# A change to a kernel

A Trainium2 kernel in raw Bass. Each change is traced through the code before it is run; then its result is given, and at the end why.

## The inputs

From the reference program:

~~~python
kernel_name = 'mk_flamingo_gated_d1_seqx_r8_b4b61e'
~~~

The reference program's inputs, by name, type and shape:

~~~text
x: float32 [16, 128, 128]
ctx_2048: float32 [16, 128, 256]
mask_BxS2_fk1: float32 [16, 128]
g_xattn: float32 [1]
g_ffn: float32 [1]
L0_xattn_W_src: float32 [256, 256]
L0_xattn_b_src: float32 [256]
L0_xattn_W_tgt: float32 [128, 128]
L0_xattn_b_tgt: float32 [128]
L0_xattn_W_out: float32 [128, 256]
L0_xattn_b_out: float32 [128]
L0_ffn_w1: float32 [8, 352, 128]
L0_ffn_w2: float32 [8, 128, 352]
L0_ffn_w3: float32 [8, 352, 128]
L0_ffn_new_w1: float32 [1, 352, 128]
L0_ffn_new_w2: float32 [1, 128, 352]
L0_ffn_new_w3: float32 [1, 352, 128]
L0_ffn_gate_weight: float32 [8, 128]
L0_ffn_new_gate_weight: float32 [1, 128]
L0_ffn_gate_bias: float32 [1]
~~~

## The kernel

This version passes the check below. Parts that the changes do not touch are left out, as marked.

~~~python
from contextlib import ExitStack
import concourse.bass as bass
from concourse import mybir
ALU = mybir.AluOpType
ACT = mybir.ActivationFunctionType
AX = mybir.AxisListType
F32 = mybir.dt.float32
BF16 = mybir.dt.bfloat16
I32 = mybir.dt.int32
F32R = mybir.dt.float32r
P = 128
NB = 16
D = 128
FC = 2
H, HD = 8, 16
HP = 32
UN = 4
NG = NB // UN
GT = UN * P
NE, HID = 9, 352
CH = [0, 128, 224]
NC = len(CH)
# ... lines 23 to 29 stand in the diff
C_ID, C_WEIGHT = D, D + 1
CAP = NB * P + P
EARLY = (TR, TR)
TILES = EARLY + (NT - sum(EARLY),)
PACK, SHIFT = TR // 2, NE
NOWHERE = 1 << 20
SCALE = HD ** -0.5
MASKED = -1.0e30
LN_EPS = 1e-5
TOP_EPS = 1e-20
KNEE = 8.0
FLOOR = -88.72
STRETCH = 1024.0
SWITCH = 3
FIRST = {"ident": P, "head_rows": HH, "gates": 2, "b_key": 1, "b_qry": 1, "b_val": D}
CONSTS = {"mask_t": NB, "b_res": D, "rows_below": P, "experts": NE, "first_rows": NE, "first_ids": 2 * UN, "nowhere": 1, "gate_b": NE, "rows_of": P, "blocks": NB}
ROW_CONSTS = {"first_tiles": NE, "experts_upto": NE * NE, "tiles": NT, "digits": NT}
ROUNDER = 1.5 * 2.0 ** 23
NCTX, WARM = 3, 24
def build(nc, x, ctxT, mask, first, consts, row_consts, w_srcT, w_tgtT, w_outT, w13T, w2T, gateT, x_rows, y_rows, out):
    with ExitStack() as ctx:
        def sb(name, shape, dt=F32):
            return ctx.enter_context(nc.sbuf_tensor(name, shape, dt))
        def ps(name, shape):
            return ctx.enter_context(nc.psum_tensor(name, shape, F32))
        def sem(name):
            return ctx.enter_context(nc.semaphore(name))
# ... lines 57 to 65 left out
        w_src = sb("w_src", [P, FC, 2 * D])
        w_tgt = sb("w_tgt", [P, D])
        w_out, w_outg = sb("w_out", [P, 2, D]), sb("w_outg", [P, 2, D])
        b_key, b_qry, b_val = part["b_key"], part["b_qry"], part["b_val"]
        b_res, b_resg, mask_t = part["b_res"], sb("b_resg", [P, D]), part["mask_t"]
        bias_b = sb("bias_b", [P, NB * P], BF16)
        share = sb("share", [P, P], BF16)
        minus_half, minus_one, spare = sb("minus_half", [P, UN]), sb("minus_one", [P, UN]), sb("spare", [P, 3 * D], BF16)
        xs = sb("xs", [P, NB, D])
# ... lines 75 to 78 left out
        vals, factors = sb("vals", [P, NB, H, HD + 1]), sb("factors", [P, NB, HD + 1])
# ... lines 80 to 83 left out
        rden, upd, ulT = sb("rden", [P, 2, H]), sb("upd", [P, 2, D]), sb("ulT", [P, 2, 2, P])
        st2, mv2, ve2, rs2 = sb("st2", [P, 2, 6]), sb("mv2", [P, 2, 2]), sb("ve2", [P, 2]), sb("rs2", [P, 2])
        gate_w, gate_bb = sb("gate_w", [P, NE]), part["gate_b"]
        GZ = UN * NE
        z, logits, sigs = sb("z", [P, GZ]), sb("logits", [P, GZ + 1]), sb("sigs", [P, GZ + 1])
        over = sb("over", [P, GZ])
        key = sb("key", [P, UN, NE])
        top, top_at = sb("top", [P, UN, 8]), sb("top_at", [P, UN, 8], mybir.dt.uint32)
        choices, chosen_of = sb("choices", [P, 2, UN, NE]), sb("chosen_of", [P, 2, UN, NE])
        slots_of = sb("slots_of", [P, 2, UN, NE])
        both = sb("both", [P, UN, NE], BF16)
        total, sel_sig = sb("total", [P, UN]), sb("sel_sig", [P, 2, UN])
        placed = sb("placed", [P, 2, UN + 1, NE])
        rows_below, ones = sb("rows_below", [P, P], BF16), sb("ones", [P, P], BF16)
        slot_f, slot = sb("slot_f", [P, 2, UN]), sb("slot", [P, 2, 2, UN], I32)
        stage = sb("stage", [P, 2, 2, UN, RW])
        in_tiles, tile_count, tiles_of = sb("in_tiles", [1, NE]), sb("tile_count", [1, NE]), sb("tiles_of", [1, NE])
        upto, end, jump = sb("upto", [1, NE, NE]), sb("end", [1, NE]), sb("jump", [1, NE])
        reach, step_of, used = sb("reach", [1, NE + 1]), sb("step_of", [1, NE]), sb("used", [1, NE + 1])
        jumped, row_f, row_of = sb("jumped", [1, NT, NE]), sb("row_f", [1, NT]), sb("row_of", [1, NT], I32)
        passed, expert_f = sb("passed", [1, NT, NE]), sb("expert_f", [1, NT])
# ... lines 105 to 116 stand in the diff
        token, apart = sb("token", [P, SUMMED]), sb("apart", [P, SUMMED, NB])
        w13_high, w13_low = sb("w13_high", [P, NE, 2, HID], F32R), sb("w13_low", [P, NE, 2, HID], F32R)
        with ExitStack() as projections:
            mask_b, ctx_r, xn1, xn1T, kT = (projections.enter_context(nc.sbuf_tensor(n, shape, F32)) for n, shape in (
                ("mask_b", [P, NB * P]), ("ctx_r", [P, NCTX, FC, GT]), ("xn1", [P, 2, UN, D]), ("xn1T", [P, 2, GT]), ("kT", [P, 2, GT])))
        w2 = sb("w2", [P, NE, NC, D])
        score_ps = ps("score_ps", [P, 2, H, P])
        pt_ps = ps("pt_ps", [P, 2, UN, P])
        ps_a, ps_b = ps("ps_a", [P, GT]), ps("ps_b", [P, GT])
        bank = [score_ps[:, i // 2, UN * (i % 2):UN * (i % 2) + UN, :] for i in range(4)]
        bank += [pt_ps[:, 0, :, :], pt_ps[:, 1, :, :]]
        bank = [b.rearrange("p a t -> p (a t)") for b in bank] + [ps_a[:, :], ps_b[:, :]]
        ld_src, ld_first, ld_rest, ld_tgt, ld_out, ld_gate, ld_row = (sem(n) for n in (
            "ld_src", "ld_first", "ld_rest", "ld_tgt", "ld_out", "ld_gate", "ld_row"))
        ones_set = sem("ones_set")
        ld_x = [sem(f"ld_x{n}") for n in range(NG)]
        ld_ctx, ld_msk = [sem(f"ld_ctx{n}") for n in range(NG)], [sem(f"ld_msk{n}") for n in range(NG)]
        ld_w2, st_pad = sem("ld_w2"), sem("st_pad")
        ld_w13 = [sem(f"ld_w13_{n}") for n in range(NE // 3)]
        st_rows = [sem(f"st_rows{n}") for n in range(UN)]
        ld_tile = [sem(f"ld_tile{n}") for n in range(TR)]
        st_last = [sem(f"st_last{n}") for n in range(UN)]
        st_y = [sem(f"st_y{n}") for n in range(TR)]
        ld_y = [sem(f"ld_y{n}") for n in range(len(PARTS))]
        x2_stored, x2_back, st_out = sem("x2_stored"), sem("x2_back"), sem("st_out")
        dve_chain, act_chain, pool_set, table_chain = sem("dve_chain"), sem("act_chain"), sem("pool_set"), sem("table_chain")
        scaled_w = sem("scaled_w")
        stats1, var1, rstd1, ln1 = sem("stats1"), sem("var1"), sem("rstd1"), sem("ln1")
        scale1 = sem("scale1")
        xn1_turned, xn1_copied = sem("xn1_turned"), sem("xn1_copied")
        v_mm, k_mm, q_mm, r_mm = sem("v_mm"), sem("k_mm"), sem("q_mm"), sem("r_mm")
        v_done, k_done, q_done, r_done = sem("v_done"), sem("k_done"), sem("q_done"), sem("r_done")
        kh_pool, kh_dve, kh_act, res_done, bias_set = sem("kh_pool"), sem("kh_dve"), sem("kh_act"), sem("res_done"), sem("bias_set")
        v_set, scores, lessened, prob = (sem(n) for n in ("v_set", "scores", "lessened", "prob"))
        pt_a, pt_b, pt_copied, pv, o_copied = sem("pt_a"), sem("pt_b"), sem("pt_copied"), sem("pv"), sem("o_copied")
        o_turned, rdened, normed, ul_turned, ul_copied = (sem(n) for n in ("o_turned", "rdened", "normed", "ul_turned", "ul_copied"))
        o_mm, x2_done, eps_added, var2, rstd2, ln2 = (sem(n) for n in (
            "o_mm", "x2_done", "eps_added", "var2", "rstd2", "ln2"))
        lg_mm, lg_kept, lg_ready, sig_exp, route_chain = (sem(n) for n in (
            "lg_mm", "lg_kept", "lg_ready", "sig_exp", "route_chain"))
        spaced = sem("spaced")
        ids_cast, ids_copied, kept, w_high, w_low = sem("ids_cast"), sem("ids_copied"), sem("kept"), sem("w_high"), sem("w_low")
        pad_set, chosen, ranked, ranks_kept, weighed, label_set, rows_known, table_set = (sem(n) for n in (
            "pad_set", "chosen", "ranked", "ranks_kept", "weighed", "label_set", "rows_known", "table_set"))
        x_turned, x_high, x_low, h1_mm, h3_mm, silu_done, hid_done = (sem(n) for n in (
            "x_turned", "x_high", "x_low", "h1_mm", "h3_mm", "silu_done", "hid_done"))
        hid_turned, hid_copied, y_mm, y_done, y_added = (sem(n) for n in ("hid_turned", "hid_copied", "y_mm", "y_done", "y_added"))
        last_copied, st_zero, token_known, row_chosen, summed, last_out, last_added = sem("last_copied"), sem("st_zero"), sem("token_known"), sem("row_chosen"), sem("summed"), sem("last_out"), sem("last_added")
# ... lines 165 to 175 left out
        def tile_turns(step, between):
            for k in range(NT + 3):
                step(k, k % TR, k // TR)
                between(k)
        def has(k, lag):
            return 0 <= k - lag < NT
        def sum_bank(u):
            return bank[(2, 3, 6, 7)[u]]
        def in_switch(k):
            return k == SWITCH
        def is_last(t):
            return t == NT - 1
        @block.sync
        def _(sp):
            def load_x(n):
                sp.dma_start(xs[:, n * UN:(n + 1) * UN, :], x[:, n * UN:(n + 1) * UN, :]).then_inc(ld_x[n], 16)
            def load_ctx(j):
                cols = slice(j * GT, (j + 1) * GT)
                sp.dma_start(ctx_r[:, j % NCTX, :, :], ctxT[:, :, cols]).then_inc(ld_ctx[j], 16)
            def load_mask(j):
                cols = slice(j * GT, (j + 1) * GT)
                sp.dma_start(mask_b[:, cols], mask[cols].partition_broadcast(P)).then_inc(ld_msk[j], 16)
            def load_w13(n):
                sp.dma_start(w13_low[:, 3 * n:3 * n + 3].bitcast(F32), w13T[3 * n:3 * n + 3].rearrange("e p a b -> p e a b")).then_inc(ld_w13[n], 16)
            sp.dma_start(w_src[:], w_srcT).then_inc(ld_src, 16)
            load_ctx(0)
            sp.dma_start(w_tgt[:], w_tgtT).then_inc(ld_tgt, 16)
# ... lines 203 to 208 left out
            sp.dma_start(gate_w[:], gateT).then_inc(ld_gate, 16)
            load_w13(0)
            load_x(3)
            sp.wait_ge(r_mm, 2 + NG - NCTX)
# ... lines 213 to 216 left out
            sp.dma_start(row_cst[:], row_consts).then_inc(ld_row, 16)
            sp.wait_ge(pad_set, 2)
            sp.dma_start(x_rows[NE * CAP:NE * CAP + P], pads[:, 0, :]).then_inc(st_pad, 16)
            sp.dma_start(x_rows[0:NE * CAP].rearrange("(p n r) w -> p n (r w)", p=P, r=NE),
                         pads[:].rearrange("p r w -> p (r w)").unsqueeze(1).to_broadcast([P, CAP // P, NE * RW])).then_inc(st_pad, 16)
            sp.wait_ge(scores, 2 * UN + 1)
            sp.dma_start(w2[:], w2T.rearrange("e p a b -> p e a b")).then_inc(ld_w2, 16)
            sp.dma_start(y_rows.rearrange("(p n) d -> p n d", p=P), pads[:, 0:1, 0:D].to_broadcast([P, 2 * NB, D])).then_inc(st_zero, 16)
            out_tok = out.rearrange("b t d -> (b t) d").rearrange("(p n) d -> p n d", p=P)
            AHEAD = 4
            for n in range(len(EARLY)):
                if n == 1:
                    sp.wait_ge(x2_done, NB * 2 - 1)
                    sp.dma_start(out.rearrange("b t d -> t b d"), xs[:]).then_inc(x2_stored, 16)
                sp.wait_ge(rows_known, n + 1)
                rows = [sp.value_load(row_of[0:1, n * TR + r:n * TR + r + 1], min_val=0, max_val=NE * CAP) for r in range(AHEAD)]
                for p in range(UN):
                    sp.wait_ge(st_rows[p], (NG - len(EARLY) + n) * 32)
                for r in range(TR):
                    if n >= 1:
                        sp.wait_ge(ids_cast, (n - 1) * TR + r + 1)
                        sp.wait_ge(y_done, (n - 1) * TR + r + 1)
                    row = rows[r] if r < AHEAD else sp.value_load(row_of[0:1, n * TR + r:n * TR + r + 1], min_val=0, max_val=NE * CAP)
                    sp.dma_start(xg[:, r, :], x_rows[bass.ds(row, P), :]).then_inc(ld_tile[r], 16)
            sp.wait_ge(rows_known, len(TILES))
            for p in range(UN):
                sp.wait_ge(st_last[p], 32)
            for t in range(sum(EARLY), NT):
                sp.wait_ge(ids_cast, t + 1 - TR)
                sp.wait_ge(y_done, t + 1 - TR)
                row = sp.value_load(row_of[0:1, t:t + 1], min_val=0, max_val=NE * CAP)
                sp.dma_start(xg[:, t % TR, :], x_rows[bass.ds(row, P), :]).then_inc(ld_tile[t % TR], 16)
            sp.wait_ge(x2_stored, 16)
            sp.wait_ge(ln2, NB)
            sp.dma_start(xs[:], out_tok).then_inc(x2_back, 16)
            for r in range(TR):
                sp.wait_ge(st_y[r], (NT // TR - (1 if r >= TR - SUMMED else 0)) * 16)
            y_tok = y_rows.rearrange("(p n c) d -> p n c d", p=P, c=2)
            sp.wait_ge(x2_back, 16)
            for g, here in enumerate(PARTS):
                sp.dma_start(ys[:, here, :, :], y_tok[:, here, :, :]).then_inc(ld_y[g], 16)
            for g, here in enumerate(PARTS):
                sp.wait_ge(y_added, 2 * g + 2)
                sp.dma_start(out_tok[:, here, :], xs[:, here, :]).then_inc(st_out, 16)
            sp.wait_ge(st_out, 16 * len(PARTS))
        @block.scalar
        def _(act):
            act.dma_start(xs[:, 0:UN, :], x[:, 0:UN, :]).then_inc(ld_x[0], 16)
            act.dma_start(fst[:], first).then_inc(ld_first, 16)
            act.dma_start(w_out[:], w_outT).then_inc(ld_out, 16)
            act.dma_start(xs[:, UN:2 * UN, :], x[:, UN:2 * UN, :]).then_inc(ld_x[1], 16)
            act.dma_start(cst[:], consts).then_inc(ld_rest, 16)
            def norm(j):
                act.wait_ge(rstd1, j + 1)
                if j >= 2:
                    act.wait_ge(xn1_turned, j - 1)
                for b in range(UN):
                    at = j * UN + b
                    last = nc.scalar.activation(xn1[:, j % 2, b, :], xs[:, at, :], ACT.Identity, scale=rs1[:, at:at + 1], bias=off1[:, at:at + 1])
                last.then_inc(ln1, 1)
            def high(e):
# ... lines 278 to 280 left out
            def scale_out():
# ... lines 282 to 284 left out
                nc.scalar.activation(w_outg[:], w_out[:], ACT.Copy, scale=tgates[:, 0:1]).then_inc(scaled_w, 1)
            def scale_bias():
                act.wait_ge(ld_rest, 16)
                nc.scalar.activation(b_resg[:], b_res[:], ACT.Copy, scale=tgates[:, 0:1]).then_inc(scaled_w, 1)
            act.wait_ge(ld_first, 16)
            for j in range(NG):
# ... lines 291 to 298 left out
                for h in range(KH_DVE, HH):
                    last = nc.scalar.activation(kheads[:, h, j * GT:(j + 1) * GT], kT[:, j % 2, :], ACT.Copy,
                                                scale=head_rows[:, h:h + 1])
# ... lines 302 to 339 left out
            def sigmoid_exps(g):
# ... lines 341 to 343 left out
                nc.scalar.activation(sigs[:], logits[:], ACT.Exp, scale=-1.0).then_inc(sig_exp, 1)
# ... lines 345 to 347 left out
                    act.wait_ge(o_mm, min(k - 3, NB))
                low, high = 0 if on(k, 2) else 1, 2 if on(k, 3) else 1
                nc.scalar.copy(ulT[:, k % 2, low:high, :], ps_b[:, low * P:high * P].rearrange("p (a t) -> p a t", a=high - low)).then_inc(ul_copied, 1)
            turns(step)
            nc.scalar.preload_act_table(ACT.Silu)
            turned_back(NB + 1)
            def tile(k, r, i):
                if has(k, 0) and not in_switch(k):
                    act.wait_ge(x_turned, k + 1)
                    if k >= 2:
                        act.wait_ge(h3_mm, k - 1)
                    nc.scalar.copy(xg_high[:, r % 2, :], bank[6][:, 0:P]).then_inc(x_high, 1)
                if has(k, 1):
                    t, q = k - 1, (r - 1) % 2
                    act.wait_ge(h1_mm, t + 1)
                    if t >= 2:
                        act.wait_ge(hid_done, t - 1)
                    nc.scalar.activation(gated[:, q, :], bank[q][:, 0:HID], ACT.Silu).then_inc(silu_done, 1)
                if k == SWITCH - 1:
                    turned_back(NB + 2)
                if has(k, 3) and not in_switch(k):
# ... lines 369 to 377 stand in the diff
                    if t >= 2:
                        act.wait_ge(y_mm, t - 1)
                    nc.scalar.copy(hidT[:, q, :, :], bank[4][:, 0:NC * P].rearrange("p (c t) -> p c t", c=NC)).then_inc(hid_copied, 1)
            def between(k):
                if k == SWITCH - 1:
                    nc.scalar.preload_act_table(ACT.Exp)
                    sigmoid_exps(NG - 1)
                    nc.scalar.preload_act_table(ACT.Silu)
            tile_turns(tile, between)
            for u in range(BY_PE[0]):
                act.wait_ge(summed, u + 1)
                nc.scalar.copy(chosen_rows[:, 0, u * UN:(u + 1) * UN, :], sum_bank(u).rearrange("p (b d) -> p b d", b=UN)).then_inc(last_out, 1)
        @block.gpsimd
        def _(pool):
            nc.gpsimd.memset(ones[:], 1.0).then_inc(ones_set, 1)
            nc.gpsimd.memset(minus_half[:], -0.5)
            nc.gpsimd.memset(minus_one[:], -1.0)
            nc.gpsimd.memset(share[:], 1.0 / RH)
            nc.gpsimd.memset(zero[:], 0)
            nc.gpsimd.memset(vals[:, :, :, HD:HD + 1], 1.0)
            nc.gpsimd.memset(pads[:], 0.0).then_inc(pad_set, 1)
# ... lines 399 to 401 left out
            def rstd(j):
                here = slice(j * UN, (j + 1) * UN)
                pool.wait_ge(var1, j + 1)
                nc.gpsimd.tensor_tensor(rs1[:, here], ve1[:, here], minus_half[:], ALU.pow).then_inc(scale1, 1)
                nc.gpsimd.tensor_tensor(less1[:, here], mv1[:, here, 0], minus_one[:], ALU.mult).then_inc(scale1, 1)
                pool.wait_ge(scale1, 2 * j + 2)
                nc.gpsimd.tensor_tensor(off1[:, here], less1[:, here], rs1[:, here], ALU.mult).then_inc(rstd1, 1)
# ... lines 409 to 411 left out
            nc.gpsimd.tensor_copy(pads[:, :, C_ID], part["nowhere"].to_broadcast([P, NE])).then_inc(pad_set, 1)
            rstd(1)
            pool.wait_ge(scaled_w, 2)
            for j in range(NG):
# ... lines 416 to 423 left out
                here = xs[:, j * UN:(j + 1) * UN, :]
                nc.gpsimd.tensor_tensor(here, here, b_resg[:].unsqueeze(1).to_broadcast([P, UN, D]), ALU.add).then_inc(res_done, 1)
            def step(k, r, i):
                if on(k, 0):
                    if after(k, UN):
                        pool.wait_ge(pv, k - UN + 1)
                    nc.gpsimd.tensor_tensor(v_cur[:, r, :, 0:HD + 1], vals[:, k, :, :], factors[:, k:k + 1, :].to_broadcast([P, H, HD + 1]), ALU.mult).then_inc(v_set, 1)
# ... lines 431 to 440 left out
            def keep(b):
                par, place = b // UN % 2, b % UN
                pool.wait_ge(ln2, b + 1)
                nc.gpsimd.tensor_copy(stage[:, par, 1, place, 0:D], stage[:, par, 0, place, 0:D]).then_inc(kept, 1)
            def rstd2_of(b):
                q = b % 2
                pool.wait_ge(var2, b + 1)
                nc.gpsimd.tensor_scalar(ve2[:, q:q + 1], mv2[:, q, 1:2], LN_EPS, None, ALU.add).then_inc(eps_added, 1)
# ... lines 449 to 455 left out
                spaces[0] += 1
                pool.wait_ge(spaced, spaces[0])
            def short_space():
                third = spaces[0] % 3
                if spaces[0] >= 3:
                    pool.wait_ge(spaced, spaces[0] - 2)
                nc.gpsimd.memset(spare[:, third * D:(third + 1) * D], 0.0).then_inc(spaced, 1)
                spaces[0] += 1
            def scatter(g, p, copies=(0, 1)):
                par = g % 2
                pool.wait_ge(label_set, g + 1)
                if g == 0 and p == 0:
                    pool.wait_ge(st_pad, 2 * 16)
                pool.wait_ge(kept, g * UN + p + 1)
                for c in copies:
                    pool.indirect_dma_start(x_rows[:, :], bass.IndirectOffsetOnAxis(ap=slot[:, par, c, p:p + 1], axis=0), stage[:, par, c, p, :], None,
                                            bounds_check=last_slot, oob_is_err=False).then_inc(st_rows[p] if g < NG - 1 else st_last[p], 16)
            pool.wait_ge(v_done, NG + 1)
            pool.wait_ge(q_done, NG + 1)
            pool.wait_ge(bias_set, 2)
            last_slot = pool.to_reg(NE * CAP - 1)
# ... lines 477 to 491 stand in the diff
            keep(NB - 2)
            rstd2_of(NB - 1)
            scatter(NG - 2, 1)
            scatter(NG - 2, 2)
            keep(NB - 1)
            scatter(NG - 2, 3)
            for k in range(NT - SUMMED):
                tile(k, k % TR)
                if k == 1:
                    for p in range(UN):
                        scatter(NG - 1, p)
            pool.wait_ge(x2_back, 16)
            for u in range(BY_PE[0]):
                here = slice(u * UN, (u + 1) * UN)
                pool.wait_ge(last_out, u + 1)
                nc.gpsimd.tensor_tensor(xs[:, here, :], xs[:, here, :], chosen_rows[:, 0, here, :], ALU.add).then_inc(last_added, 1)
        @block.vector
        def _(dve):
            links = [0]
            def link(ins):
                links[0] += 1
                ins.then_inc(dve_chain, 1)
# ... lines 514 to 518 left out
            def stats(j):
# ... lines 520 to 526 left out
                here = slice(j * UN, (j + 1) * UN)
                nc.vector.tensor_scalar(ve1[:, here], mv1[:, here, 1], LN_EPS, None, ALU.add).then_inc(var1, 1)
# ... lines 529 to 531 left out
            def from_consts():
# ... lines 533 to 539 left out
                nc.vector.memset(experts_packed[:, NT // PACK:], 0)
# ... lines 541 to 550 left out
            for j in range(NG):
                r, here, cols = j % 2, slice(j * UN, (j + 1) * UN), slice(j * GT, (j + 1) * GT)
                dve.wait_ge(v_mm, j + 1)
                nc.vector.tensor_tensor(vals[:, here, :, 0:HD], bank[0].rearrange("p (b h d) -> p b h d", b=UN, h=H),
                                        b_val[:].rearrange("p (h d) -> p h d", h=H).unsqueeze(1).to_broadcast([P, UN, H, HD]), ALU.add).then_inc(v_done, 1)
# ... lines 556 to 561 left out
                nc.vector.scalar_tensor_tensor(kT[:, r, :], bank[1], b_key[:, 0:1], mask_b[:, cols], ALU.add, ALU.mult).then_inc(k_done, 1)
                dve.wait_ge(q_mm, j + 1)
                nc.vector.scalar_tensor_tensor(qT[:, cols], bank[2], b_qry[:, 0:1], mask_b[:, cols], ALU.add, ALU.mult).then_inc(q_done, 1)
# ... lines 565 to 572 left out
                nc.vector.tensor_tensor(xs[:, here, :], bank[3].rearrange("p (b d) -> p b d", b=UN), xs[:, here, :], ALU.add).then_inc(r_done, 1)
# ... lines 574 to 578 left out
            LINKS = {"clamp": 1, "keys": 4, "choose": 3, "weigh": 4, "place": 2}
# ... lines 580 to 590 left out
            def add_one(g):
                route_links.clear()
                dve.wait_ge(sig_exp, g + 1)
                route_link(g, "keys", nc.vector.tensor_scalar(sigs[:], sigs[:], 1.0, None, ALU.add))
                route_link(g, "keys", nc.vector.reciprocal(sigs[:], sigs[:]))
            def above_knee(g):
# ... lines 597 to 599 left out
                route_link(g, "keys", nc.vector.scalar_tensor_tensor(flat_key, over[:], STRETCH, flat_key, ALU.mult, ALU.add))
# ... lines 601 to 612 left out
            def mark_top(g):
# ... lines 614 to 619 left out
                nc.vector.tensor_tensor(both[:], choices[:, 0, :, :], choices[:, 1, :, :], ALU.add).then_inc(chosen, 1)
# ... lines 621 to 626 left out
            def weigh(g):
# ... lines 628 to 630 left out
                route_link(g, "weigh", nc.vector.tensor_reduce(sel_sig[:], chosen_of[:], AX.X, ALU.add))
                route_link(g, "weigh", nc.vector.scalar_tensor_tensor(total[:], sel_sig[:, 0, :], TOP_EPS, sel_sig[:, 1, :], ALU.add, ALU.add))
# ... lines 633 to 636 left out
                nc.vector.scalar_tensor_tensor(stage[:, g % 2, :, :, C_WEIGHT], sel_sig[:], tgates[:, 1:2], total[:].unsqueeze(1).to_broadcast([P, 2, UN]),
                                               ALU.mult, ALU.mult).then_inc(weighed, 1)
                nc.vector.tensor_scalar(stage[:, g % 2, :, :, C_ID], part["first_ids"].rearrange("p (c b) -> p c b", c=2), 2.0 * UN * P * g, None, ALU.add)
                assert route_links["weigh"] == LINKS["weigh"]
            def place_rows(g):
# ... lines 642 to 644 left out
                route_link(g, "place", nc.vector.tensor_tensor(flat_slots, flat_choices, of_choices(ranked_row), ALU.mult))
                route_link(g, "place", nc.vector.tensor_reduce(slot_f[:], slots_of[:], AX.X, ALU.add))
                assert route_links["place"] == LINKS["place"]
            def label_rows(g):
                nc.vector.tensor_copy(slot[:, g % 2], slot_f[:]).then_inc(label_set, 1)
            def maxima(k, r, half):
                here = slice(half * UN, (half + 1) * UN)
                dve.wait_ge(scores, 2 * k + half + 1)
                nc.vector.tensor_reduce(less[:, r % 2, here], score_ps[:, r % 2, here, :], AX.X, ALU.max, negate=True).then_inc(lessened, 1)
# ... lines 654 to 662 left out
            def norm2(b):
                q, par, place = b % 2, b // UN % 2, b % UN
                dve.wait_ge(rstd2, b + 1)
                if b >= 2 * UN:
                    dve.wait_ge(st_rows[place], (b // UN - 1) * 32)
                nc.vector.scalar_tensor_tensor(stage[:, par, 0, place, 0:D], xs[:, b, :], mv2[:, q, 0:1], rs2[:, q:q + 1].to_broadcast([P, D]),
                                               ALU.subtract, ALU.mult).then_inc(ln2, 1)
            def logits_of(g):
                dve.wait_ge(lg_mm, g * UN + UN)
                nc.vector.tensor_tensor(z[:].rearrange("p (b e) -> p b e", b=UN), ps_b[:, 3 * P:3 * P + GZ].rearrange("p (b e) -> p b e", b=UN),
                                        gate_bb[:].unsqueeze(1).to_broadcast([P, UN, NE]), ALU.add).then_inc(lg_kept, 1)
            def keep_ranks(g):
                dve.wait_ge(ranked, g + 1)
                nc.vector.tensor_tensor(placed[:, g % 2], ps_b[:, 3 * P + GZ:3 * P + 2 * GZ + NE].rearrange("p (b e) -> p b e", e=NE),
                                        placed[:, (g + 1) % 2, UN:UN + 1, :].to_broadcast([P, UN + 1, NE]), ALU.add).then_inc(ranks_kept, 1)
            def second(b):
# ... lines 679 to 682 left out
                nc.vector.tensor_tensor(xs[:, b, :], ps_b[:, 2 * P:3 * P], xs[:, b, :], ALU.add).then_inc(x2_done, 1)
# ... lines 684 to 732 left out
            def count_tiles(n):
# ... lines 734 to 737 left out
                table_link(nc.vector.tensor_scalar(in_tiles[:], rows, spare, 1.0 / P, ALU.add, ALU.mult))
                table_link(nc.vector.scalar_tensor_tensor(tile_count[:], in_tiles[:], ROUNDER, part["first_tiles"][0:1], ALU.add, ALU.subtract))
                table_link(nc.vector.tensor_tensor(tiles_of[:], tile_count[:], used[:, 0:NE], ALU.subtract))
            def pass_tiles(n):
# ... lines 742 to 744 left out
                table_link(nc.vector.tensor_reduce(end[:], upto[:], AX.X, ALU.add))
                nc.vector.scalar_tensor_tensor(jump[:], used[:, 1:NE + 1], float(CAP // P), tile_count[:], ALU.add, ALU.subtract)
                table_link(nc.vector.tensor_tensor(passed[:, first], part["tiles"][0:1, first].unsqueeze(2).to_broadcast(by_expert),
                                                   end[:].unsqueeze(1).to_broadcast(by_expert), ALU.is_ge))
            def table_rows(n):
# ... lines 750 to 753 left out
                nc.vector.tensor_reduce(expert_f[:, first], passed[:, first], AX.X, ALU.add)
                table_link(nc.vector.tensor_reduce(row_f[:, first], jumped[:, first], AX.X, ALU.add))
                nc.vector.scalar_tensor_tensor(digits[:, first], expert_f[:, first], NE - 1.0, part["digits"][0:1, first], ALU.min, ALU.mult)
                table_link(nc.vector.scalar_tensor_tensor(row_f[:, first], row_f[:, first], used[:, 0:1], part["tiles"][0:1, first], ALU.add, ALU.add))
                nc.vector.tensor_scalar(row_of[:, at:at + tiles], row_f[:, first], float(NE * CAP // P), float(P), ALU.min, ALU.mult).then_inc(rows_known, 1)
                table_link(nc.vector.tensor_reduce(packed_f[:, packs], digits[:, first].rearrange("p (n d) -> p n d", d=PACK), AX.X, ALU.add))
                nc.vector.tensor_copy(experts_packed[:, packs], packed_f[:, packs]).then_inc(table_set, 1)
            def table_used(n):
                tiles, first, by_expert = table_span(n)
                table_link(nc.vector.tensor_scalar(reach[:, 1:NE + 1], end[:], float(tiles), None, ALU.min))
                if n:
                    table_link(nc.vector.tensor_tensor(step_of[:], reach[:, 1:NE + 1], reach[:, 0:NE], ALU.subtract))
                    table_link(nc.vector.tensor_tensor(used[:, 0:NE], used[:, 0:NE], step_of[:], ALU.add))
                else:
                    table_link(nc.vector.tensor_tensor(used[:, 0:NE], reach[:, 1:NE + 1], reach[:, 0:NE], ALU.subtract))
            turns(step)
            unturn(NB - 1, 1)
            norm2(NB - 2)
            table_used(0)
            table_counts(1)
            def tokens_of_last():
                for t in range(NT - SUMMED, NT):
                    dve.wait_ge(ld_tile[t % TR], (t // TR + 1) * 16)
                nc.vector.tensor_scalar(token[:], xg[:, TR - SUMMED:TR, C_ID], 0.5, -0.25, ALU.mult, ALU.add).then_inc(token_known, 1)
                dve.wait_ge(token_known, 1)
                nc.vector.tensor_scalar(token[:], token[:], ROUNDER, ROUNDER, ALU.add, ALU.subtract).then_inc(token_known, 1)
                dve.wait_ge(token_known, 2)
                nc.vector.tensor_tensor(apart[:], token[:].unsqueeze(2).to_broadcast([P, SUMMED, NB]), part["blocks"].unsqueeze(1).to_broadcast([P, SUMMED, NB]),
                                        ALU.subtract).then_inc(token_known, 1)
                dve.wait_ge(token_known, 3)
            def choose_rows(u, n):
                here = slice(u * UN, (u + 1) * UN)
                nc.vector.tensor_tensor(chosen_rows[:, n, here], part["rows_of"].unsqueeze(1).to_broadcast([P, UN, P]),
# ... lines 787 to 795 stand in the diff
                nc.vector.tensor_copy(xg_high[:, r % 2, :], bank[6][:, 0:P]).then_inc(x_high, 1)
            def result_in_switch(t):
                dve.wait_ge(y_mm, t + 1)
                nc.vector.tensor_scalar(yt[:, t, :], bank[5][:, 0:D], xg[:, t, C_WEIGHT:C_WEIGHT + 1], None, ALU.mult).then_inc(y_done, 1)
            def turned_in_switch(t):
                dve.wait_ge(hid_turned, t + 1)
                nc.vector.tensor_copy(hidT[:, t % 2, :, :], bank[4][:, 0:NC * P].rearrange("p (c t) -> p c t", c=NC)).then_inc(hid_copied, 1)
            def within(k):
                if k == SWITCH:
                    table_rows(1)
                    result_in_switch(k - 3)
                    turned_in_switch(k - 2)
                    add_one(NG - 1)
                if k == 4:
                    above_knee(NG - 1)
                if k == 5:
                    mark_top(NG - 1)
                if k == 6:
                    keep_ranks(NG - 1)
                    place_rows(NG - 1)
                    label_rows(NG - 1)
                if k == 9:
                    table_rows(2)
            def tile(k, r, i):
                if in_switch(k):
                    high_in_switch(k, r)
                if has(k, 0):
# ... lines 823 to 825 left out
                    nc.vector.tensor_tensor(xg_low[:, r % 2, :], bank[6][:, 0:P], xg_high[:, r % 2, :].bitcast(F32), ALU.subtract).then_inc(x_low, 1)
                within(k)
                if has(k, 1):
# ... lines 829 to 833 left out
                    nc.vector.tensor_tensor(hid[:, q, :], gated[:, q, :], bank[2 + q][:, 0:HID], ALU.mult).then_inc(hid_done, 1)
                if has(k, 3):
                    t, place = k - 3, (r - 3) % TR
                    turn = i if r >= 3 else i - 1
                    if t < NT - SUMMED:
                        cast_ids(t, place, turn)
                if is_last(k - 1):
                    tokens_of_last()
                    dve.wait_ge(hid_turned, NT)
                    dve.wait_ge(y_mm, NT - 2)
                    nc.vector.tensor_copy(hidT[:, (NT - 1) % 2, :, :], bank[0][:, 0:NC * P].rearrange("p (c t) -> p c t", c=NC)).then_inc(last_copied, 1)
# ... lines 845 to 863 left out
            for u in range(NB // UN):
                for n in range(SUMMED):
                    choose_rows(u, n)
            for g, here in enumerate(PARTS):
                u = here.start // UN
                if u in BY_PE:
                    dve.wait_ge(summed, u + 1)
                    base = sum_bank(u)[:, here.start % UN * D:((here.stop - 1) % UN + 1) * D].rearrange("p (b d) -> p b d", d=D)
                else:
                    dve.wait_ge(last_added, u + 1)
                    base = xs[:, here, :]
                dve.wait_ge(ld_y[g], 16)
                nc.vector.tensor_tensor(xs[:, here, :], base, ys[:, here, 0, :], ALU.add).then_inc(y_added, 1)
                dve.wait_ge(y_added, 2 * g + 1)
                nc.vector.tensor_tensor(xs[:, here, :], xs[:, here, :], ys[:, here, 1, :], ALU.add).then_inc(y_added, 1)
                dve.wait_ge(y_added, 2 * g + 2)
        @block.tensor
        def _(pe):
            pe.wait_ge(ones_set, 1)
            for n in range(WARM):
                nc.tensor.matmul(bank[5], ones[:], ones[:].unsqueeze(1).to_broadcast([P, UN, P]), start=True, stop=True)
            pe.wait_ge(ld_src, 16)
            def values(j):
                here = j % NCTX
                pe.wait_ge(ld_ctx[j], 16)
                pe.wait_ge(v_done, j + 1)
                for b in range(UN):
                    for f in range(FC):
                        last = nc.tensor.matmul(bank[0][:, b * P:(b + 1) * P], ctx_r[:, here, f, b * P:(b + 1) * P], w_src[:, f, D:2 * D],
                                                start=(f == 0), stop=(f == FC - 1))
                last.then_inc(v_mm, 1)
            def keys(j):
                pe.wait_ge(k_done, j + 1)
                for f in range(FC):
                    last = nc.tensor.matmul(bank[1], w_src[:, f, 0:D], ctx_r[:, j % NCTX, f, :], start=(f == 0), stop=(f == FC - 1))
# ... lines 899 to 907 left out
            def queries_and_rest(j):
# ... lines 909 to 913 left out
                nc.tensor.matmul(bank[2], w_tgt[:], xn1T[:, r, :], start=True, stop=True).then_inc(q_mm, 1)
                pe.wait_ge(scaled_w, 1)
                pe.wait_ge(r_done, j + 1)
                for b in range(UN):
                    last = nc.tensor.matmul(bank[3][:, b * P:(b + 1) * P], xn1T[:, r, b * P:(b + 1) * P], w_outg[:, 0, :], start=True, stop=True)
# ... lines 919 to 940 left out
            def step(k, r, i):
# ... lines 942 to 971 left out
                if on(k, 1):
                    b, q, place = k - 1, (r - 1) % 2, (r - 1) % UN
# ... lines 974 to 976 left out
                    for h in range(H):
                        pe.wait_ge(pt_copied, b * 2 + 1 + h // UN) if h % UN == 0 else None
                        row = HP * (h % UN)
                        last = nc.tensor.matmul(ps_a[row:row + HP, (h // UN) * P:(h // UN + 1) * P], v_cur[:, place, h, :], probsT[:, q, h, :],
# ... lines 981 to 993 left out
            def keep_busy(free_bank, times):
                for n in range(times):
                    nc.tensor.matmul(bank[free_bank], ones[:], ones[:].unsqueeze(1).to_broadcast([P, UN, P]), start=True, stop=True)
# ... lines 997 to 1005 left out
            def turn_rows(k):
# ... lines 1007 to 1013 left out
                if on(k, 3):
# ... lines 1015 to 1018 left out
                    last = nc.tensor.transpose(ps_b[:, P:2 * P], stage[:, b // UN % 2, 0, b % UN, 0:D], ident)
# ... lines 1020 to 1042 left out
            def unpack_next(i, n):
                if i * TR + n * PACK < NT:
                    pe.reg_load(late if n % 2 else early, experts_packed[0:1, bass.ds(i * 2 + n, 1)])
            def expert_of(t):
                if t not in unpacked:
                    pack = pe.snap(early if t % TR < PACK else late, min_val=0, max_val=SHIFT ** PACK - 1)
                    unpacked[t] = pe.snap(pack // SHIFT ** (t % PACK) % SHIFT)
                return unpacked[t]
            def hidden(dst, q, e, a):
                def of(w):
                    return w[:, bass.ds(e, 1), a, :].rearrange("p o h -> p (o h)")
                nc.tensor.matmul(dst[:, 0:HID], xg_low[:, q, :], of(w13_high), start=True, stop=False)
                nc.tensor.matmul(dst[:, 0:HID], xg_high[:, q, :], of(w13_low), start=False, stop=False)
                return nc.tensor.matmul(dst[:, 0:HID], xg_high[:, q, :], of(w13_high), start=False, stop=True)
            unpack_next(0, 0)
            def tile(k, r, i):
                if has(k, 0):
# ... lines 1060 to 1062 left out
                    nc.tensor.transpose(bank[6][:, 0:P], xg[:, r, 0:D], ident).then_inc(x_turned, 1)
                if in_switch(k):
                    gate_and_out(NB + 2)
                if has(k, 1):
# ... lines 1067 to 1071 left out
                    hidden(bank[q], q, e, 0).then_inc(h1_mm, 1)
                    hidden(bank[2 + q], q, e, 1).then_inc(h3_mm, 1)
                if has(k, 0):
                    if r % PACK == PACK - 1:
                        if r == TR - 1 and i < len(EARLY):
# ... lines 1077 to 1081 left out
                if has(k, 3):
                    t3, q3 = k - 3, (r - 3) % 2
                    e3 = expert_of(k - 3)
                    into = bank[5]
                    if is_last(t3):
                        pe.wait_ge(last_copied, 1)
                        into = bank[1]
                    else:
                        pe.wait_ge(hid_copied, t3 + 1)
                        if t3 >= 1:
                            pe.wait_ge(y_done, t3)
                    for c in range(NC):
                        last = nc.tensor.matmul(into[:, 0:D], hidT[:, q3, c, :], w2[:, bass.ds(e3, 1), c, :].rearrange("p o d -> p (o d)"),
                                                start=(c == 0), stop=(c == NC - 1))
                    last.then_inc(y_mm, 1)
                if has(k, 2) and not is_last(k - 2):
# ... lines 1098 to 1101 left out
                    for c, c0 in enumerate(CH):
                        last = nc.tensor.transpose(bank[4][:, c * P:(c + 1) * P], hid[:, q2, c0:c0 + P], ident)
                    last.then_inc(hid_turned, 1)
                if is_last(k - 1):
                    pe.wait_ge(hid_done, NT)
                    for c, c0 in enumerate(CH):
                        last = nc.tensor.transpose(bank[0][:, c * P:(c + 1) * P], hid[:, (NT - 1) % 2, c0:c0 + P], ident)
                    last.then_inc(hid_turned, 1)
            def between(k):
                if k == 0:
                    gate_and_out(NB + 1)
                if k == 5:
                    rank(NG - 1)
            tile_turns(tile, between)
            pe.wait_ge(ranks_kept, NG)
            pe.wait_ge(hid_done, NT)
            pe.wait_ge(y_done, NT)
            for u in range(NB // UN):
                if u == BY_PE[0]:
                    pe.wait_ge(x2_back, 16)
                pe.wait_ge(row_chosen, SUMMED * (u + 1))
                for b in range(UN):
                    here = sum_bank(u)[:, b * D:(b + 1) * D]
# ... lines 1125 to 1131 stand in the diff
           L0_ffn_gate_weight, L0_ffn_new_gate_weight, L0_ffn_gate_bias):
    import numpy as np
    import concourse.bacc as bacc
    from concourse.bass_utils import run_bass_kernel_spmd
    def split(a):
        return a.reshape(-1, P, a.shape[1]).transpose(1, 0, 2)
    ew1 = np.concatenate([L0_ffn_w1, L0_ffn_new_w1], axis=0)
    ew2 = np.concatenate([L0_ffn_w2, L0_ffn_new_w2], axis=0)
    ew3 = np.concatenate([L0_ffn_w3, L0_ffn_new_w3], axis=0)
    w2_rows = np.zeros((NE, NC * P, D), np.float32)
    w2_rows[:, :2 * P] = ew2.transpose(0, 2, 1)[:, :2 * P]
    w2_rows[:, NC * P + 2 * P - HID:] = ew2.transpose(0, 2, 1)[:, 2 * P:]
    parts = {
        "ident": np.eye(P),
        "head_rows": (np.arange(P)[:, None] // HD % HH == np.arange(HH)) * SCALE,
        "experts": np.arange(NE),
        "first_tiles": ROUNDER + np.arange(NE) * (CAP // P),
        "experts_upto": (np.arange(NE)[None, :] <= np.arange(NE)[:, None]).reshape(-1),
        "tiles": np.arange(NT),
        "first_rows": np.arange(NE) * CAP,
        "first_ids": (np.arange(UN) * 2 * P + np.arange(2)[:, None]).reshape(1, -1) + np.arange(P)[:, None] * 2,
# ... lines 1153 to 1156 left out
        "b_key": np.asarray(L0_xattn_b_src)[0:D, None],
        "b_qry": np.asarray(L0_xattn_b_tgt)[:, None],
        "b_val": np.asarray(L0_xattn_b_src)[D:2 * D],
# ... lines 1160 to 1162 left out
        "digits": np.tile(float(SHIFT) ** np.arange(PACK), NT // PACK),
        "rows_below": np.arange(P)[:, None] < np.arange(P)[None, :],
    }
    first, consts = (np.concatenate([np.broadcast_to(parts[n], (P, w)) for n, w in widths.items()], axis=1).astype(np.float32)
                     for widths in (FIRST, CONSTS))
    row_consts = np.concatenate([parts[n] for n in ROW_CONSTS]).astype(np.float32).reshape(1, -1)
    arrays = {
# ... lines 1170 to 1178 left out
        "w13T": np.stack([ew1.transpose(0, 2, 1), ew3.transpose(0, 2, 1)], axis=2),
        "w2T": w2_rows.reshape(NE, NC, P, D).transpose(0, 2, 1, 3),
        "gateT": np.concatenate([L0_ffn_gate_weight, L0_ffn_new_gate_weight], axis=0).T,
# ... lines 1182 to 1185 left out
    out = nc.dram_tensor("out_0", (NB, P, D), F32, kind="ExternalOutput").ap()
    x_rows = nc.dram_tensor("x_rows", (NE * CAP + P, RW), F32).ap()
    y_rows = nc.dram_tensor("y_rows", (2 * NB * P, D), F32).ap()
    build(nc, *args, x_rows, y_rows, out)
    r = run_bass_kernel_spmd(nc, [arrays], core_ids=[0])
    return r.results[0]["out_0"]
~~~

## The check

Each version is built for the chip and then run in the instruction-level simulator with its race detector on. The run must end, and the outputs must be finite and agree with the reference within bounds. A version can fail by a data race, a semaphore race, a deadlock, NaN or inf, wrong values, a read of memory that it has not written, or a refusal by the build. The simulator fills memory that was never written with NaN and refuses most reads of bytes that still belong to an earlier tile.

## Change 1, to the kernel above

~~~diff
--- before.py
+++ after.py
@@ -23,7 +23,7 @@
 KH_POOL, KH_DVE = 1, 2
 HH, RH = H // 2, P // 2
 NT = 2 * NB + NE - 1
-TR = 8
+TR, YR = 8, 16
 PARTS = [slice(0, 4), slice(4, 8), slice(8, 12), slice(12, 14), slice(14, 16)]
 RW = D + 2
 SUMMED, BY_PE = 2, (1, 2, 3)
@@ -105,12 +105,12 @@
         digits, packed_f = sb("digits", [1, NT]), sb("packed_f", [1, NT // PACK])
         experts_packed = sb("experts_packed", [1, NT // PACK + 1], I32)
         pads = sb("pads", [P, NE, RW])
-        ids_in = sb("ids_in", [P, TR], I32)
-        xg, xg_high, xg_low, ids, zero = sb("xg", [P, TR, RW]), sb("xg_high", [P, 2, P], F32R), sb("xg_low", [P, 2, P], F32R), sb("ids", [P, TR], I32), sb("zero", [P, 1], I32)
+        ids_in = sb("ids_in", [P, YR], I32)
+        xg, xg_high, xg_low, ids, zero = sb("xg", [P, TR, RW]), sb("xg_high", [P, 2, P], F32R), sb("xg_low", [P, 2, P], F32R), sb("ids", [P, YR], I32), sb("zero", [P, 1], I32)
         flat = [t[:].rearrange("p a h t -> p (a h t)") for t in (probs, probsT)]
         gated, hid = (flat[0][:, i * 2 * HID:(i + 1) * 2 * HID].rearrange("p (r h) -> p r h", r=2) for i in range(2))
         hidT = flat[1][:, 0:2 * NC * P].rearrange("p (r c t) -> p r c t", r=2, c=NC)
-        yt = flat[1][:, 2 * NC * P:2 * NC * P + TR * D].rearrange("p (r d) -> p r d", r=TR)
+        yt = vals[:].rearrange("p b h d -> p (b h d)")[:, 0:YR * D].rearrange("p (r d) -> p r d", r=YR)
         kheads = sb("kheads", [P, HH, NB * P])
         ys = kheads[:].rearrange("p h t -> p (h t)")[:, 0:2 * NB * D].rearrange("p (b c d) -> p b c d", b=NB, c=2)
         chosen_rows = kheads[:].rearrange("p h t -> p (h t)")[:, 2 * NB * D:(2 + SUMMED) * NB * P].rearrange("p (s b t) -> p s b t", s=SUMMED, b=NB)
@@ -369,9 +369,9 @@
                     t, place = k - 3, (r - 3) % TR
                     turn = i if r >= 3 else i - 1
                     act.wait_ge(y_mm, t + 1)
-                    if t >= TR:
-                        act.wait_ge(st_y[place], turn * 16)
-                    nc.scalar.activation(yt[:, place, :], bank[1 if is_last(t) else 5][:, 0:D], ACT.Copy, scale=xg[:, place, C_WEIGHT:C_WEIGHT + 1]).then_inc(y_done, 1)
+                    if t >= YR:
+                        act.wait_ge(st_y[place], (turn + 1 - YR // TR) * 16)
+                    nc.scalar.activation(yt[:, t % YR, :], bank[1 if is_last(t) else 5][:, 0:D], ACT.Copy, scale=xg[:, place, C_WEIGHT:C_WEIGHT + 1]).then_inc(y_done, 1)
                 if has(k, 2) and not is_last(k - 2) and not in_switch(k):
                     t, q = k - 2, r % 2
                     act.wait_ge(hid_turned, t + 1)
@@ -477,15 +477,18 @@
             turns(step)
             last_row = pool.to_reg(2 * NB * P - 1)
             def tile(k, r):
+                s = k % YR
                 pool.wait_ge(ids_cast, k + 1)
-                nc.gpsimd.tensor_tensor(ids[:, r:r + 1], ids_in[:, r:r + 1], zero[:], ALU.add).then_inc(ids_copied, 1)
+                if k >= YR:
+                    pool.wait_ge(st_y[r], (k // TR + 1 - YR // TR) * 16)
+                nc.gpsimd.tensor_tensor(ids[:, s:s + 1], ids_in[:, s:s + 1], zero[:], ALU.add).then_inc(ids_copied, 1)
                 pool.wait_ge(ids_copied, k + 1)
                 if k == 0:
                     pool.wait_ge(st_zero, 16)
                 if k < 3 * TR:
                     short_space()
                 pool.wait_ge(y_done, k + 1)
-                pool.indirect_dma_start(y_rows[:, :], bass.IndirectOffsetOnAxis(ap=ids[:, r:r + 1], axis=0), yt[:, r, :], None,
+                pool.indirect_dma_start(y_rows[:, :], bass.IndirectOffsetOnAxis(ap=ids[:, s:s + 1], axis=0), yt[:, s, :], None,
                                         bounds_check=last_row, oob_is_err=False).then_inc(st_y[r], 16)
             rstd2_of(NB - 2)
             scatter(NG - 2, 0)
@@ -787,9 +790,9 @@
                                         apart[:, n, here].unsqueeze(2).to_broadcast([P, UN, P]), ALU.is_equal).then_inc(row_chosen, 1)
             def cast_ids(t, place, turn):
                 dve.wait_ge(ld_tile[place], turn * 16 + 16)
-                if t >= TR:
-                    dve.wait_ge(st_y[place], turn * 16)
-                nc.vector.tensor_copy(ids_in[:, place:place + 1], xg[:, place, C_ID:C_ID + 1]).then_inc(ids_cast, 1)
+                if t >= YR:
+                    dve.wait_ge(ids_copied, t + 1 - YR)
+                nc.vector.tensor_copy(ids_in[:, t % YR:t % YR + 1], xg[:, place, C_ID:C_ID + 1]).then_inc(ids_cast, 1)
             def high_in_switch(k, r):
                 dve.wait_ge(x_turned, k + 1)
                 dve.wait_ge(h3_mm, k - 1)
@@ -1125,7 +1128,7 @@
                     if u in BY_PE:
                         nc.tensor.matmul(here, ident, xs[:, u * UN + b, :], start=True, stop=False)
                     for n in range(SUMMED):
-                        last = nc.tensor.matmul(here, chosen_rows[:, n, u * UN + b, :], yt[:, TR - SUMMED + n, :], start=(n == 0 and u not in BY_PE), stop=(n == SUMMED - 1))
+                        last = nc.tensor.matmul(here, chosen_rows[:, n, u * UN + b, :], yt[:, (NT - SUMMED + n) % YR, :], start=(n == 0 and u not in BY_PE), stop=(n == SUMMED - 1))
                 last.then_inc(summed, 1)
 def kernel(x, ctx_2048, mask_BxS2_fk1, g_xattn, g_ffn, L0_xattn_W_src, L0_xattn_b_src, L0_xattn_W_tgt, L0_xattn_b_tgt,
            L0_xattn_W_out, L0_xattn_b_out, L0_ffn_w1, L0_ffn_w2, L0_ffn_w3, L0_ffn_new_w1, L0_ffn_new_w2, L0_ffn_new_w3,
~~~

### Trace

1. The diff, hunk by hunk.
- Constants: `YR = 16` is new and `TR` stays 8.
- Buffers: `ids_in` and `ids` grow from 8 to 16 columns. `yt` leaves `flat[1]` (probsT) for the first `YR * D` floats of `vals`, with 16 slots.
- Scalar: the `st_y[place]` wait starts at t = 16 with value `(turn + 1 - YR // TR) * 16`. The slot becomes `t % YR`.
- Pool `tile`: slot `s = k % YR`. A wait on `st_y[r]` is added from k = 16. The scatter reads `ids[:, s]` and `yt[:, s]` and still increments `st_y[r]`, r = k % 8.
- Vector `cast_ids`: the `st_y[place]` wait from t = 8 goes. A wait on `ids_copied` from t = 16 replaces it, and the slot is `t % YR`.
- Tensor: the last matmuls read `yt[:, (NT - SUMMED + n) % YR]`.

2. Sizes. NT = 2*16 + 9 - 1 = 40. `vals` holds 16*8*17 = 2176 floats per partition and `yt` needs 16*128 = 2048, so it fits. The two id buffers grow by 32 bytes each. All are F32 or I32 as before, so operand dtypes do not change: the matmul takes F32 `yt`, and ScalarE and VectorE write SBUF.

3. Does the new home of `yt` meet live `vals`? The printed readers of `vals` are Pool's `tensor_tensor(v_cur[:, r, :, 0:HD + 1], vals[:, k, :, :], ...)`, the last at k = 15, with `v_set`. The first `yt` write is `result_in_switch(0)` on Vector at k = 3, behind `dve.wait_ge(y_mm, t + 1)`. PE raises `y_mm` after the pv matmuls of block 15, which read `v_cur`. PE's wait on `v_set` falls in left-out lines (974 to 976), but `v_cur` is its operand there. ScalarE's first `yt` write, t = 1, sits behind `y_mm` >= 2. Nothing printed points to an overlap.

4. Slots of the last tiles. t = 38 and 39 give 38 % 16 = 6 and 39 % 16 = 7. The matmul reads (38 + n) % 16 = 6 and 7, after `pe.wait_ge(y_done, NT)`. Pool scatters only k = 0..37, whose k = 22 and 23 used those slots before. ScalarE at t = 38 has turn 4, so it waits `st_y[6]` >= 48, the third scatter at place 6 (k = 6, 14, 22). The arithmetic names the right scatter.

5. The `ids_in` chain. `cast_ids` at t = 16 waits `ids_copied` >= 1, i.e. Pool has copied column 0 of tile 0. At t = 37 it waits >= 22, tile 21, slot 5 = 37 % 16. Pool's copies wait on each other through `pool.wait_ge(ids_copied, k + 1)`, so this counter is unambiguous. The `xg` slot is still guarded by the loader's `ids_cast` and `y_done` waits.

6. The `ids` chain on Pool. At k = 16, `ids[:, 0]` is overwritten while the scatter of k = 0 may still read its offsets, so the added wait is `st_y[0]` >= (2 + 1 - 2)*16 = 16. At k = 24 it is 32, at k = 37 it is `st_y[5]` >= 48. The values match the scatter 16 tiles back if increments arrive one scatter at a time.

7. Can increments of different scatters meet that wait? `st_y[0]` is raised by k = 0, 8, 16, 24 and 32. In the former code `cast_ids(8)` waited `st_y[0]` >= 16 and ScalarE's result 8 did the same, so scatter 8 could be issued only after scatter 0 had completed. ScalarE's wait now begins at t = 16 and the one in `cast_ids` is gone, so each thing scatter 8 waits for must be checked.

8. Scatter 8 needs `ids_cast` >= 9, whose Vector line now waits only for `ld_tile[0]` >= 32. It needs `ids_copied` >= 9, Pool's own copy. It needs `y_done` >= 9, from ScalarE with `y_mm` >= 9 and no `st_y` wait as 8 < 16. `short_space` waits only on `spaced`. The sync queue's load of tile 8 waits on `st_rows`, `ids_cast` and `y_done`. None of these needs scatter 0 finished. Pool's new wait is off at k = 8. Scatters 0 and 8 can therefore be in flight together on `st_y[0]`.

9. Does the Pool queue put them in order? The Trainium skill's DMA page says that nothing orders DMAs across the 16 engines, that each engine posts its own +1, and that two DMAs in flight on one semaphore can let a wait pass before the earlier has landed. Its remedy is one semaphore per in-flight slot. There are now 16 slots and 8 semaphores. While two scatters of one place are in flight, with 10 increments from the earlier and 6 from the later, its semaphore reads 16 and both ScalarE and Pool pass their waits for it, with the earlier scatter's slot of `yt` and `ids` still being read.

10. Is this shape already used in the code? `st_rows[p]` also carries several groups, but the last group is sent to `st_last[p]`, and `norm2` waits `st_rows[place]` for b >= 8. Whether every earlier group pair is closed depends on left-out Vector order. The separate `st_last` does not settle `st_y`, which has no such split.

11. Later trips. Scatter 16 is issued after `st_y[0]` >= 16, which does not prove scatter 0 or 8 complete. The wait for 32 at t = 24 can then be met by scatters 0, 8 and 16. The same holds for each of the eight places. The final sync waits, 80 for places 0 to 5 and 64 for 6 and 7, count every scatter, so they are sound.

12. Deadlock. Scatter 0 and 8 are issued before any new wait on Pool, and ScalarE's t = 16 wait needs only those, so no cycle arises. ScalarE's results can run up to 16 tiles ahead of the store.

13. Weighing. Space, indices, aliasing and the id chain close. What remains is that `st_y[r]` has two unordered scatters outstanding while a wait for one of them stands. It holds on the dependency structure whatever the timing. The data race on `yt` and `ids` follows from the same gap, but the ambiguous wait is the thing met first. The forecast is a semaphore race at the t = 16 waits on `st_y[0]`, with some doubt over whether the simulator takes scatters of one Pool queue as ordered.

Verdict before the run: it fails with a semaphore race (chance of passing: 14 in 100).

### Result

The version failed with a semaphore race.

~~~text
SemaphoreRace: Activation (I-1411) waits for semaphore $143 st_y2 >= 16, which can be met by Pool (I-1931) (incremented it to 16) and also by Pool (I-1987) (incremented it to 32): on hardware the wait may pass after either.
~~~

## Trying a fix

Steps 7 to 9 found this, at place 0. On `st_y2` the Activation wait for 16 is tile 18's; the Pool increments to 16 and 32 are scatters 2 and 10. Scatter 10 must follow scatter 2's completion: Pool's own wait can supply that without more semaphores.

~~~diff
--- before.py
+++ after.py
@@ -480,6 +480,6 @@
                 s = k % YR
                 pool.wait_ge(ids_cast, k + 1)
-                if k >= YR:
-                    pool.wait_ge(st_y[r], (k // TR + 1 - YR // TR) * 16)
+                if k >= TR:
+                    pool.wait_ge(st_y[r], k // TR * 16)
                 nc.gpsimd.tensor_tensor(ids[:, s:s + 1], ids_in[:, s:s + 1], zero[:], ALU.add).then_inc(ids_copied, 1)
                 pool.wait_ge(ids_copied, k + 1)
~~~

Scatter k now follows the full count of scatter k - 8, so its increments come after those that any `st_y` wait counted. At k = 16 the count 32 also covers scatter 0, whose `ids` column is overwritten. The wait needs only scatters already issued, so no cycle arises, and the 16 slots stay. The remaining doubt is a fault hidden by the first, most likely around `yt` in `vals` or in left-out lines. Chance of passing: 86 in 100.

The patched version passed the check.

The run confirms that Pool's wait closes the race; the patched version was not run on a chip. It cures the fault with more order than slot reuse needs: at most one scatter per place is in flight, so overlap of scatters k - 8 and k is given up. Sixteen slots remain. "must follow" holds only while both share `st_y[2]`; a semaphore per slot would also do.

## Why change 1 failed

An increment that a wait did not count is safe when it is ordered after the wait, or after the increments that it counted; this rule is settled from the checker's source. Before the change, `turn * 16` under `if t >= TR:` in Vector and ScalarE gave that order.

A chip could be harmed too: ScalarE may overwrite `yt` slot 2 while scatter 2 still reads it (not run).

The trace in hindsight. Steps 7 to 9 decided it. Step 13 is false in place: "at the t = 16 waits on `st_y[0]`". The message names place 2; it does not tell why places 0 and 1 were not named first. Step 3 rested on left-out lines for PE's `v_set` wait, and step 10 left the `st_rows` question open; the patched version passes with both unchanged, which settles them for the check only. The doubt in step 13, whether one Pool queue orders its scatters, is settled for the checker in the case shown: for this wait it does not take the increments of scatters 2 and 10 on `st_y2` as ordered. The data race on `yt` and `ids` that the trace derived is closed in the patched version by Pool's wait from k = 8, which makes each later count at a place prove the earlier scatters there complete.

To carry over. When a ring of DMA source slots is deepened and its reuse waits move to the new depth, check that the completion semaphores grow with it, or that each later transfer on a semaphore is still ordered after the increments that an earlier wait counted, or after that wait; the order may come from the issuer's own wait or through another engine. Otherwise two transfers can be in flight on one semaphore, and a count of 16 no longer proves that the earlier has finished.
